# Placement of the next entry's first layer norm in the last head group's loop, and the waits before the output projection

A Trainium2 kernel in raw Bass, reviewed for correctness before it was run.

## The reference

~~~python
import numpy as np
import jax
import jax.numpy as jnp
def _softmax(x, axis=-1):
    return jax.nn.softmax(x, axis=axis)
def _gelu(x):
    return jax.nn.gelu(x, approximate=True)
def _silu(x):
    return jax.nn.silu(x)
def _sigmoid(x):
    return jax.nn.sigmoid(x)
def _layernorm(x, axis=-1, eps=1e-05):
    m = jnp.mean(x, axis=axis, keepdims=True)
    v = jnp.var(x, axis=axis, keepdims=True)
    return (x - m) / jnp.sqrt(v + eps)
def _scatter_add(tgt, idx, src, axis=0):
    return tgt.at[idx].add(src)
def _segment_sum(src, seg, n):
    return jax.ops.segment_sum(src, seg, n)
kernel_name = 'mk_adaln_d1_jaxref_r4_bde05e'
def setup_inputs(seed: int=0):
    np.random.seed(seed)
    _w = jnp.asarray
    def _L0_attn_setup():
        import jax, jax.numpy as jnp
        import numpy as np
        ROPE_THETA = 10000.0
        def _apply_rope(x, theta=ROPE_THETA):
            L, d_k = (x.shape[-2], x.shape[-1])
            inv_freq = 1.0 / theta ** (jnp.arange(0, d_k, 2, dtype=jnp.float32) / d_k)
            ang = jnp.arange(L, dtype=jnp.float32)[:, None] * inv_freq[None, :]
            ang = jnp.repeat(ang, 2, axis=-1)
            xr = x.reshape(x.shape[:-1] + (d_k // 2, 2))
            rot = jnp.stack((-xr[..., 1], xr[..., 0]), axis=-1).reshape(x.shape)
            return x * jnp.cos(ang) + rot * jnp.sin(ang)
        key = jax.random.key(seed)
        k1, k2, k3 = jax.random.split(key, 3)
        B, L, D = (2, 512, 512)
        std_qkv = np.sqrt(2.0 / (D + 3 * D)).astype(np.float32)
        std_o = np.sqrt(2.0 / (D + D)).astype(np.float32)
        return {'x': jax.random.normal(k1, (B, L, D), dtype=jnp.float32), 'W_qkv': jax.random.normal(k2, (3 * D, D), dtype=jnp.float32) * std_qkv, 'W_o': jax.random.normal(k3, (D, D), dtype=jnp.float32) * std_o}
    _L0_attn_in = _L0_attn_setup()
    def _L0_ffn_setup():
        import jax, jax.numpy as jnp
        import numpy as np
        TOP_K = 2
        key = jax.random.key(seed)
        k0, k1, k2, k3 = jax.random.split(key, 4)
        B, S, D, E, H = (4, 256, 512, 16, 256)
        x = jax.random.normal(k0, (B, S, D), jnp.float32) * 0.02
        Wg = jax.random.normal(k1, (E, D), jnp.float32) * 0.02
        balance_bias = jnp.zeros((E,), jnp.float32)
        W1 = jax.random.normal(k2, (E, D, H), jnp.float32) * 0.02
        W2 = jax.random.normal(k3, (E, H, D), jnp.float32) * 0.02
        return {'x': x, 'Wg': Wg, 'balance_bias': balance_bias, 'W1': W1, 'W2': W2}
    _L0_ffn_in = _L0_ffn_setup()
    _L0_c = _w((lambda *s: np.random.randn(*s).astype(np.float32) * 0.05)(4, 512))
    _L0_wmod = _w((lambda *s: np.random.randn(*s).astype(np.float32) * 0.05)(512, 6 * 512) * 512 ** (-0.5))
    _d = {'L0_attn_x': _L0_attn_in['x'], 'L0_attn_W_qkv': _L0_attn_in['W_qkv'], 'L0_attn_W_o': _L0_attn_in['W_o'], 'L0_ffn_Wg': _L0_ffn_in['Wg'], 'L0_ffn_balance_bias': _L0_ffn_in['balance_bias'], 'L0_ffn_W1': _L0_ffn_in['W1'], 'L0_ffn_W2': _L0_ffn_in['W2'], 'L0_c': _L0_c, 'L0_wmod': _L0_wmod}
    _x0 = _d['L0_attn_x']
    _d['L0_attn_x'] = jax.random.normal(jax.random.fold_in(jax.random.key(seed), 1), (4, 1024, 512), dtype=_x0.dtype)
    del _x0
    return _d
def reference(L0_attn_x, L0_attn_W_qkv, L0_attn_W_o, L0_ffn_Wg, L0_ffn_balance_bias, L0_ffn_W1, L0_ffn_W2, L0_c, L0_wmod):
    def _L0_attn_ref(x, W_qkv, W_o):
        import jax, jax.numpy as jnp
        import numpy as np
        ROPE_THETA = 10000.0
        def _apply_rope(x, theta=ROPE_THETA):
            L, d_k = (x.shape[-2], x.shape[-1])
            inv_freq = 1.0 / theta ** (jnp.arange(0, d_k, 2, dtype=jnp.float32) / d_k)
            ang = jnp.arange(L, dtype=jnp.float32)[:, None] * inv_freq[None, :]
            ang = jnp.repeat(ang, 2, axis=-1)
            xr = x.reshape(x.shape[:-1] + (d_k // 2, 2))
            rot = jnp.stack((-xr[..., 1], xr[..., 0]), axis=-1).reshape(x.shape)
            return x * jnp.cos(ang) + rot * jnp.sin(ang)
        B, L, D = x.shape
        H = 16
        dh = D // H
        qkv = jnp.einsum('bld,ed->ble', x, W_qkv)
        q, k, v = jnp.split(qkv, 3, axis=-1)
        q = q.reshape(B, L, H, dh).transpose(0, 2, 1, 3)
        k = k.reshape(B, L, H, dh).transpose(0, 2, 1, 3)
        v = v.reshape(B, L, H, dh).transpose(0, 2, 1, 3)
        q = _apply_rope(q)
        k = _apply_rope(k)
        scale = 1.0 / np.sqrt(dh).astype(np.float32)
        att = jnp.einsum('bhqd,bhkd->bhqk', q, k) * scale
        causal = jnp.tril(jnp.ones((L, L), dtype=bool))
        att = jnp.where(causal, att, -jnp.inf)
        p = jax.nn.softmax(att, axis=-1)
        y = jnp.einsum('bhqk,bhkd->bhqd', p, v)
        y = y.transpose(0, 2, 1, 3).reshape(B, L, D)
        return jnp.einsum('bld,ed->ble', y, W_o)
    def _L0_ffn_ref(x, Wg, balance_bias, W1, W2):
        import jax, jax.numpy as jnp
        import numpy as np
        TOP_K = 2
        B, S, D = x.shape
        E = Wg.shape[0]
        xf = x.reshape(-1, D)
        T = xf.shape[0]
        gate_logits = xf @ Wg.T
        gate_scores = jax.nn.sigmoid(gate_logits + balance_bias)
        topk_scores, topk_idx = jax.lax.top_k(gate_scores, TOP_K)
        topk_scores = topk_scores / (topk_scores.sum(-1, keepdims=True) + 1e-06)
        combine = jnp.zeros((T, E), xf.dtype).at[jnp.arange(T)[:, None], topk_idx].add(topk_scores)
        h = jax.nn.silu(jnp.einsum('td,edh->teh', xf, W1))
        out = jnp.einsum('teh,te,ehd->td', h, combine, W2)
        return out.reshape(B, S, D)
    x = L0_attn_x
    mod = (_silu(L0_c) @ L0_wmod).reshape(L0_c.shape[0], 6, 1, -1)
    sa, ca, ga, sb, cb, gb = (mod[:, 0], mod[:, 1], mod[:, 2], mod[:, 3], mod[:, 4], mod[:, 5])
    ga = (2 * (ga >= 0) - 1) * jnp.maximum(jnp.abs(ga), 0.25)
    gb = (2 * (gb >= 0) - 1) * jnp.maximum(jnp.abs(gb), 0.25)
    h = _layernorm(x, axis=-1) * (1 + ca) + sa
    x = x + ga * _L0_attn_ref(h, L0_attn_W_qkv, L0_attn_W_o)
    h = _layernorm(x, axis=-1) * (1 + cb) + sb
    x = x + gb * _L0_ffn_ref(h, L0_ffn_Wg, L0_ffn_balance_bias, L0_ffn_W1, L0_ffn_W2)
    return x
_drawn_inputs = setup_inputs
def setup_inputs(seed=0):
    import zlib
    import numpy as np
    out = dict(_drawn_inputs(seed))
    spreads = {'L0_ffn_balance_bias': (0.0, 0.8)}
    factors = {'L0_attn_W_qkv': 3.076,
     'L0_attn_W_o': 2.773,
     'L0_ffn_Wg': 4.448,
     'L0_ffn_W1': 4.239,
     'L0_ffn_W2': 4.152}
    for name, (base, spread) in spreads.items():
        noise = np.random.default_rng([zlib.crc32(name.encode()), seed]).standard_normal(out[name].shape)
        drawn = base * np.exp(spread * noise) if base else spread * noise
        out[name] = jnp.asarray(drawn.astype(out[name].dtype))
    for name, factor in factors.items():
        out[name] = (out[name] * factor).astype(out[name].dtype)
    return out
~~~

## The kernel before

This version passed the check below.

Parts that the change does not touch are left out, as marked.

~~~python
import concourse.bass as bass
from concourse import mybir
from contextlib import ExitStack
B, L, D, H = 4, 1024, 512, 16
DH = D // H
E, F = 16, 256
P = 128
NT = L // P
TT = B * NT
C = D // P
HG = 4
G = H // HG
QC = 512
NQC = L // QC
EPS = 1e-5
SCALE = 1.0 / float(DH) ** 0.5
PARTS = 3 * DH
MROW = PARTS
ST_TILES = sum(2 * 4 * (qc + 1) for qc in range(NQC))
SLOTS = -(-(2 * B * L + E * (P - 1)) // P)
assert SLOTS % 4 == 0
SA, CA, GA, SB, CB, GB = range(6)
def adaln_block(nc, x, w_qkv_t, w_o_t, wg_t, bal, w1, w2, c_t, w_mod, ident, masks, rope, k_ones,
# ... lines 24 to 26 left out
    ALU, ACT, AX = mybir.AluOpType, mybir.ActivationFunctionType, mybir.AxisListType
    ds = bass.ds
    mod_dram = nc.dram_tensor("mod_dram", [6, B, D], f32, kind="Internal").ap()
    w_dram = nc.dram_tensor("w_dram", [2, G, P, C, 384], f32, kind="Internal").ap()
    x1_dram = nc.dram_tensor("x1_dram", [TT, P, D], f32, kind="Internal").ap()
    h2_dram = nc.dram_tensor("h2_dram", [TT * P, D], f32, kind="Internal").ap()
    x_tiles = x.rearrange("b (t p) d -> (b t) p d", p=P)
    ctx = ExitStack()
    with ctx:
        def sem(name):
            return ctx.enter_context(nc.semaphore(name))
# ... lines 38 to 41 left out
        def keep(name, shape, dt=f32):
            return ctx.enter_context(nc.sbuf_tensor(name, shape, dt))
        ident_f = keep("ident_f", [P, P])
        logits = keep("logits", [P, TT, E])
        with ExitStack() as part:
            def sb(name, shape, dt=f32):
                return part.enter_context(nc.sbuf_tensor(name, shape, dt))
# ... lines 49 to 83 left out
            ring = part.enter_context(nc.psum_tensor("ring", [P, 2, 512], f32))
            pair = part.enter_context(nc.psum_tensor("pair", [P, 2, 2, 512], f32))
            y_ps = part.enter_context(nc.psum_tensor("y_ps", [P, QC], f32))
            den_ps = part.enter_context(nc.psum_tensor("den_ps", [P, QC], f32))
# ... lines 88 to 185 left out
                            dve.wait_ge(mod_step, step)
                            nc.vector.scalar_tensor_tensor(out=row, in0=sign, scalar=-1.0, in1=size,
                                                           op0=ALU.add, op1=ALU.mult).then_inc(mod_ready, 1)
                @block.tensor
                def _(pe):
                    pe.wait_ge(silu_step, 4)
                    for k in range(6):
                        pe.wait_ge(raw_mod_in[k % 2], 16 * (k // 2 + 1))
                        if k >= 2:
                            pe.wait_ge(mod_ready, k - 1)
                        for c in range(C):
                            mm = nc.tensor.matmul(ring[0:B, k % 2, :], c_den[:, c, :], raw_mod[k % 2][:, c, :],
                                                  start=(c == 0), stop=(c == C - 1))
                        mm.then_inc(mod_ps, 1)
            PRIMED = 1
            mod1_in, mod2_in = sem("mod1_in"), sem("mod2_in")
            w_parts_in = [sem("w_parts_in0"), sem("w_parts_in1")]
            x_in_s = [sem(f"x_in{k}") for k in range(4)]
            stat_step, rstd_step, rstd_ready = sem("stat_step"), sem("rstd_step"), sem("rstd_ready")
            stat_ready, x_hat_ready, h_ready = sem("stat_ready"), sem("x_hat_ready"), sem("h_ready")
            ht_ps, ht_hi, ht_lo = sem("ht_ps"), sem("ht_hi"), sem("ht_lo")
            qkv_ps, rope_terms, v_ready = sem("qkv_ps"), sem("rope_terms"), sem("v_ready")
            roped, hi_ready, k_hi_ready, parts_ready = sem("roped"), sem("hi_ready"), sem("k_hi_ready"), sem("parts_ready")
            stack_ps, stack_ready = sem("stack_ps"), sem("stack_ready")
            s_ps, s_read, max_step, max_cols, max_rows, max_in = (
                sem("s_ps"), sem("s_read"), sem("max_step"), sem("max_cols"), sem("max_rows"), sem("max_in"))
            st_ps, exp_ready, pv_done, y_taken, den_step, y_ready = (
                sem("st_ps"), sem("exp_ready"), sem("pv_done"), sem("y_taken"), sem("den_step"), sem("y_ready"))
            o_ps, o_gated, x1_ready = sem("o_ps"), sem("o_gated"), sem("x1_ready")
            res_in = [sem(f"res_in{k}") for k in range(4)]
            stat2_step, stat2_ready, rstd2_step, rstd2_ready = (
                sem("stat2_step"), sem("stat2_ready"), sem("rstd2_step"), sem("rstd2_ready"))
            x_hat2, h2_ready = sem("x_hat2"), sem("h2_ready")
            h2t_ps, h2t_ready, logit_ps, logit_ready = (
                sem("h2t_ps"), sem("h2t_ready"), sem("logit_ps"), sem("logit_ready"))
            x1_out = [sem("x1_out0"), sem("x1_out1")]
            h2_out = [sem("h2_out0"), sem("h2_out1")]
            MAXES = [(h, qt, kc) for qt in range(NT) for h in range(HG) for kc in range(qt // 4 + 1)]
            NM = len(MAXES)
            PAIRS = [(qc, kt, hp) for qc in range(NQC) for kt in range(4 * (qc + 1)) for hp in range(2)]
            NP = len(PAIRS)
            PROJECT_AT = {t: t for t in range(NT)}
            TURN_AT = {t + 2: t for t in range(NT)}
            FIRST_MAX, LAST_MAX = NT + 2, NP - 3
            MAXES_AT = [range((n - FIRST_MAX) * NM // (LAST_MAX + 1 - FIRST_MAX),
                              (n + 1 - FIRST_MAX) * NM // (LAST_MAX + 1 - FIRST_MAX))
                        if FIRST_MAX <= n <= LAST_MAX else range(0) for n in range(NP)]
            NORM_AT = {3 * t + 1: t for t in range(NT)}
            NORM2_STEPS = NT + 3
            def entries(eng, body):
                with eng.Fori(0, B - 1) as b:
                    body(b, True)
                body(B - 1, False)
            def first_group(eng, b):
                return b * G if isinstance(b, int) else eng.snap(b * G)
            def uses_of(n):
                return (([("stack", 2 * TURN_AT[n])] if n in TURN_AT else [])
                        + ([("qkv", PROJECT_AT[n])] if n in PROJECT_AT else [])
                        + ([("stack", 2 * TURN_AT[n] + 1)] if n in TURN_AT else [])
                        + [("max", u) for u in MAXES_AT[n]])
            RING = [use for n in range(NP) for use in uses_of(n)]
            BANK = {use: k % 2 for k, use in enumerate(RING)}
            assert len(RING) % 2 == 0
            with nc.Block() as block:
                @block.sync
                def _(sp):
                    def load_w(b, g):
                        for k in range(2):
                            sp.dma_start(w_parts[:, g % 2, k, :, :].bitcast(f32), w_dram[k, g, :, :, :])\
                                .then_inc(w_parts_in[g % 2], 16)
                    for primed in (max_in, *x1_out, *h2_out):
                        sp.sem_inc(primed, PRIMED)
                    def load_entry(b, first):
                        if not first:
                            sp.wait_ge(h_ready, b * NT)
                            sp.wait_ge(x1_ready, PRIMED + (b - 1) * NT)
                        for k in (SA, CA):
                            sp.dma_start(mod_b[:, k, :], mod_dram[k, ds(b, 1), :].to_broadcast([P, D]))\
                                .then_inc(mod1_in, 16)
                        for t in range(NT):
                            if t >= 4:
                                sp.wait_ge(x_hat_ready, b * NT + t - 3)
                            sp.dma_start(x_in[:, t % 4, :], x_tiles[ds(b * NT + t, 1), :, :].squeeze(0))\
                                .then_inc(x_in_s[t % 4], 16)
                            if t == 3 and first:
                                sp.wait_ge(w_lo_out, 16 * 2 * G)
                                sp.wait_ge(w_hi_out, 16 * G)
                                load_w(0, 0)
                    load_entry(0, True)
                    def entry(b, more):
                        sp.wait_ge(h2_ready, PRIMED + b * NT)
                        for k in (GA, SB, CB):
                            sp.dma_start(mod_b[:, k, :], mod_dram[k, ds(b, 1), :].to_broadcast([P, D]))\
                                .then_inc(mod2_in, 16)
                        for g in range(G):
                            if g + 1 < G or more:
                                sp.wait_ge(qkv_ps, PRIMED + (b * G + g) * NT)
                                load_w(b, (g + 1) % G)
                            sp.wait_ge(max_rows, 4 * (b * G + g) + 4)
                            sp.dma_start(stack_t[MROW:MROW + 2 * HG, g % 2, 0, :, :].bitcast(f32),
                                         max_row[MROW:MROW + 2 * HG, :].unsqueeze(1).to_broadcast([2 * HG, HG, L]))\
                                .then_inc(max_in, 16)
                        if more:
                            load_entry(b + 1, False)
                        for t in range(NT + 2):
                            if t < NT:
                                if t < 4:
                                    sp.wait_ge(x_hat_ready, (b + 1 + int(more)) * NT)
                                else:
                                    sp.wait_ge(x1_ready, PRIMED + b * NT + t - 3)
# ... lines 296 to 310 left out
                def _(dve):
                    for primed in (x1_ready, s_read, y_ready, h2_ready):
                        dve.sem_inc(primed, PRIMED)
                    def first_norm(b, t):
                        def statistics(t):
                            if t >= 2:
# ... lines 317 to 345 left out
                    for t in range(NT + 1):
                        first_norm(0, t)
                    def rope(i, t):
                        dve.wait_ge(qkv_ps, PRIMED + i * NT + t + 1)
# ... lines 350 to 364 left out
                        width = min((qt + 1) * P - kc * 512, 512)
                        dst = neg_max2[:, qt - 4, h:h + 1] if kc else neg_max[:, qt, h:h + 1]
                        dve.wait_ge(s_ps, i * NM + u + 1)
                        nc.vector.tensor_reduce(dst, ring[:, BANK["max", u], 0:width], AX.X, ALU.max, negate=True)\
                            .then_inc(s_read, 1)
                    def max_to_rows(b, i):
                        dve.wait_ge(s_read, PRIMED + i * NM + NM)
                        nc.vector.tensor_tensor(neg_max[:, NT // 2:NT, :], neg_max[:, NT // 2:NT, :],
                                                neg_max2[:, :, :], ALU.min).then_inc(max_step, 1)
                        dve.wait_ge(max_step, 3 * i + 1)
                        nc.vector.tensor_copy(max_tok[:, :, 0:2 * HG:2].bitcast(f32r), neg_max[:, :, :])\
                            .then_inc(max_step, 1)
                        dve.wait_ge(max_step, 3 * i + 2)
                        nc.vector.tensor_tensor(max_tok[:, :, 1:2 * HG:2], neg_max[:, :, :],
                                                max_tok[:, :, 0:2 * HG:2], ALU.subtract).then_inc(max_step, 1)
                        dve.wait_ge(max_step, 3 * i + 3)
                        dve.wait_ge(max_in, PRIMED + 16 * i)
                        for k in range(2):
                            dve.wait_ge(x1_out[k], PRIMED + 16 * b * (NT // 2))
                        for q in range(4):
                            nc.vector.transpose(
                                max_row[MROW:P, :].rearrange("p (t q n) -> p t q n", q=4, n=32)[:, :, q, :],
                                max_tok[32 * q:32 * q + 32, :, :]).then_inc(max_rows, 1)
                    def normalise(i, g, qc):
                        part_of_y = y_t[:, g, qc * QC:(qc + 1) * QC]
                        dve.wait_ge(y_taken, PRIMED + 3 * (i * NQC + qc + 1))
                        nc.vector.reciprocal(r_den[:, :], r_den[:, :]).then_inc(den_step, 1)
                        dve.wait_ge(den_step, i * NQC + qc + 1)
                        nc.vector.tensor_tensor(part_of_y, part_of_y, r_den[:, :], ALU.mult).then_inc(y_ready, 1)
                    def prepare(b, i, n):
                        for kind, u in uses_of(n):
                            if kind == "qkv":
                                rope(i, u)
                            elif kind == "max":
                                maximum(i, u)
                        if n == LAST_MAX:
                            max_to_rows(b, i)
                    for n in range(NP):
                        prepare(0, 0, n)
                    def entry(b, more):
                        i0 = first_group(dve, b)
                        for g in range(G):
                            for n in range(NP):
                                if g + 1 < G:
                                    prepare(b, i0 + g + 1, n)
                                if n in (NT, NP - 1):
                                    normalise(i0 + g, g, int(n == NP - 1))
                                if g == G - 1 and more and n in NORM_AT:
                                    first_norm(b + 1, NORM_AT[n])
                        if more:
                            first_norm(b + 1, NT)
                        def residual(t):
                            dve.wait_ge(o_ps, b * NT + t + 1)
                            if t >= 2:
                                dve.wait_ge(x1_out[t % 2], PRIMED + 16 * (b * (NT // 2) + t // 2))
                                dve.wait_ge(x_hat2, b * NT + t - 1)
                            else:
                                dve.wait_ge(x1_out[t % 2], PRIMED + 16 * (b * (NT // 2)))
                            nc.vector.tensor_tensor(x1[:, t % 2, :], o_acc[t % 2], mod_b[:, GA, :], ALU.mult)\
                                .then_inc(o_gated, 1)
                            dve.wait_ge(res_in[t % 4], 16 * (b * (NT // 4) + t // 4 + 1))
                            dve.wait_ge(o_gated, b * NT + t + 1)
                            nc.vector.tensor_tensor(x1[:, t % 2, :], x1[:, t % 2, :], x_in[:, t % 4, :], ALU.add)\
                                .then_inc(x1_ready, 1)
                            dve.wait_ge(x1_ready, PRIMED + b * NT + t + 1)
                            if t >= 2:
                                dve.wait_ge(rstd2_ready, b * NT + t - 1)
                            nc.vector.bn_stats(stats[:, t % 2, :], x1[:, t % 2, :]).then_inc(stat2_step, 1)
                            wait_apart(dve, stat2_step, b * NT + t + 1)
                            nc.vector.bn_aggr(mean_var[:, t % 2, :], stats[:, t % 2, :]).then_inc(stat2_ready, 1)
                        dve.wait_ge(mod2_in, 48 * (b + 1))
                        def second_norm(k):
                            if k < NT:
                                residual(k)
                            if not 1 <= k <= NT:
                                return
                            t = k - 1
                            if t >= 2:
                                dve.wait_ge(h2_out[t % 2], PRIMED + 16 * (b * (NT // 2) + t // 2))
                                dve.wait_ge(h2t_ps, b * NT + t - 1)
                            nc.vector.scalar_tensor_tensor(out=x_hat_2[:, t % 2, :], in0=x1[:, t % 2, :],
                                                           scalar=mean_var[:, t % 2, 0:1], in1=mod_b[:, CB, :],
                                                           op0=ALU.subtract, op1=ALU.mult).then_inc(x_hat2, 1)
                            dve.wait_ge(rstd2_ready, b * NT + t + 1)
                            dve.wait_ge(x_hat2, b * NT + t + 1)
                            nc.vector.scalar_tensor_tensor(out=x_hat_2[:, t % 2, :], in0=x_hat_2[:, t % 2, :],
                                                           scalar=rstd[:, t % 2, 1:2], in1=mod_b[:, SB, :],
                                                           op0=ALU.mult, op1=ALU.add).then_inc(h2_ready, 1)
                        for n in range(NP if more else NORM2_STEPS):
                            if n < NORM2_STEPS:
                                second_norm(n)
                            if more:
                                prepare(b + 1, i0 + G, n)
                    entries(dve, entry)
                @block.gpsimd
                def _(pool):
                    def inverse_deviation(b, t, got, step, done):
                        wait_apart(pool, got, b * NT + t + 1)
                        nc.gpsimd.tensor_scalar(rstd[:, t % 2, 0:1], mean_var[:, t % 2, 1:2], EPS, None, ALU.add)\
                            .then_inc(step, 1)
                        pool.wait_ge(step, b * NT + t + 1)
                        nc.gpsimd.tensor_tensor(rstd[:, t % 2, 1:2], rstd[:, t % 2, 0:1], neg_half[:, :], ALU.pow)\
                            .then_inc(done, 1)
                    def first_norm(b):
                        for t in range(NT):
                            inverse_deviation(b, t, stat_ready, rstd_step, rstd_ready)
                    def split(i, t):
                        qk = rope_a[:, t % 2, :].rearrange("p (s h d) -> p s h d", s=2, d=DH)
                        out_q = parts_tok[:, t % 2, 0, :, :].rearrange("p h (s d) -> p h s d", d=DH)
                        out_k = parts_tok[:, t % 2, 1, :, :].rearrange("p h (s d) -> p h s d", d=DH)
                        pool.wait_ge(rope_terms, 3 * (i * NT + t + 1))
                        nc.gpsimd.tensor_tensor(rope_a[:, t % 2, :], rope_a[:, t % 2, :], rope_b[:, t % 2, :],
                                                ALU.add).then_inc(roped, 1)
                        wait_apart(pool, roped, i * NT + t + 1)
                        if t >= 2:
                            wait_apart(pool, stack_ps, 2 * (i * NT + t - 1))
                        nc.gpsimd.tensor_copy(out_q[:, :, 0:2, :].bitcast(f32r),
                                              qk[:, 0, :, :].unsqueeze(2).to_broadcast([P, HG, 2, DH]))\
                            .then_inc(hi_ready, 1)
                        pool.wait_ge(hi_ready, i * NT + t + 1)
                        nc.gpsimd.tensor_tensor(out_q[:, :, 2, :], qk[:, 0, :, :],
                                                out_q[:, :, 0, :], ALU.subtract)\
                            .then_inc(parts_ready, 1)
                        pool.wait_ge(k_hi_ready, i * NT + t + 1)
                        nc.gpsimd.tensor_tensor(out_k[:, :, 1, :], qk[:, 1, :, :],
                                                out_k[:, :, 0, :], ALU.subtract)\
                            .then_inc(parts_ready, 1)
                    first_norm(0)
                    for t in range(NT):
                        split(0, t)
                    def entry(b, more):
                        i0 = first_group(pool, b)
                        for g in range(1, G):
                            for t in range(NT):
                                split(i0 + g, t)
                        if more:
                            first_norm(b + 1)
                        for n in range(NP if more else NORM2_STEPS):
                            if n < NT:
                                inverse_deviation(b, n, stat2_ready, rstd2_step, rstd2_ready)
                            if more and n in PROJECT_AT:
                                split(i0 + G, PROJECT_AT[n])
                    entries(pool, entry)
                @block.scalar
                def _(act):
                    for primed in (exp_ready, logit_ready, y_taken):
                        act.sem_inc(primed, PRIMED)
                    def first_norm(b, t):
                        act.wait_ge(ht_ps, b * NT + t + 1)
                        nc.scalar.copy(h_hi[:, :, t * P:t * P + P],
                                       ring[:, t % 2, :].rearrange("p (c n) -> p c n", c=C)).then_inc(ht_hi, 1)
                    act.wait_ge(w_lo_out, 16 * 2 * G)
                    for t in range(NT):
                        first_norm(0, t)
                    def stack_part(i, g, t, s):
                        act.wait_ge(stack_ps, 2 * (i * NT + t) + s + 1)
# ... lines 521 to 542 left out
                    for n in range(NP):
                        prepare(0, 0, n)
                    def entry(b, more):
                        i0 = first_group(act, b)
                        def exponentials(i, g, n):
# ... lines 548 to 550 left out
                            if n >= 2:
                                act.wait_ge(pv_done, i * NP + n - 1)
                            if g == 0 and n == 0:
                                for k in range(2):
                                    act.wait_ge(h2_out[k], PRIMED + 16 * b * (NT // 2))
                            nc.scalar.activation(probs[:, n % 2, :, q0:QC], pair[:, n % 2, :, q0:QC], ACT.Exp,
                                                 scale=SCALE).then_inc(exp_ready, 1)
                        def take_output(i, g, qc):
                            last = sum(1 for p in PAIRS if p[0] <= qc)
                            act.wait_ge(pv_done, i * NP + last)
                            act.wait_ge(y_ready, PRIMED + i * NQC + qc)
                            if g == 0 and qc == 0:
                                act.wait_ge(x1_ready, PRIMED + b * NT)
                            for k in range(2):
                                nc.scalar.copy(r_den[64 * k:64 * k + 64, :], den_ps[64 - 64 * k:128 - 64 * k, :])\
                                    .then_inc(y_taken, 1)
                            nc.scalar.copy(y_t[:, g, qc * QC:(qc + 1) * QC], y_ps[:, :]).then_inc(y_taken, 1)
                        for g in range(G):
                            for n in range(NP):
# ... lines 570 to 572 left out
                                if n in (NT, NP - 1):
                                    take_output(i0 + g, g, int(n == NP - 1))
                                if g == G - 1 and more and n in NORM_AT:
                                    first_norm(b + 1, NORM_AT[n])
                        def second_norm(k):
                            t, u = k - 2, k - 3
# ... lines 579 to 584 left out
                            if u >= 0:
                                act.wait_ge(logit_ps, b * NT + u + 1)
                                nc.scalar.copy(logits[:, ds(b * NT + u, 1), :].squeeze(1), pair[:, u % 2, 1, 0:E])\
                                    .then_inc(logit_ready, 1)
                        for n in range(NP if more else NORM2_STEPS):
                            if n < NORM2_STEPS:
                                second_norm(n)
                            if more:
                                prepare(i0 + G, 0, n)
                    entries(act, entry)
                @block.tensor
                def _(pe):
                    pe.sem_inc(qkv_ps, PRIMED)
                    def first_norm(b, t, first):
                        pe.wait_ge(h_ready, b * NT + t + 1)
                        if t >= 2:
                            pe.wait_ge(ht_lo, b * NT + t - 1)
                        elif t == 0 and not first:
                            pe.wait_ge(s_read, PRIMED + b * G * NM)
                        for c in range(C):
# ... lines 605 to 607 left out
                    for t in range(NT):
                        first_norm(0, t, True)
                    def bank_free(i, use):
                        k = RING.index(use) - 2
# ... lines 612 to 666 left out
                    def entry(b, more):
                        wait_apart(pe, x1_ready, PRIMED + b * NT)
                        i0 = first_group(pe, b)
                        def score_columns(i, g, n, j):
                            qc, kt, hp = PAIRS[n]
                            q0 = max(0, kt * P - qc * QC)
                            diagonal = kt * P >= qc * QC
                            if n == 0 and j == 0:
                                pe.wait_ge(max_in, PRIMED + 16 * i + 16)
                                pe.wait_ge(v_ready, (i + 1) * NT)
                                if g == 0:
                                    pe.wait_ge(logit_ready, PRIMED + b * NT)
                            if j == 0:
                                pe.wait_ge(exp_ready, PRIMED + i * NP + max(n - 1, 0))
                            h = 2 * hp + j
                            mm = nc.tensor.matmul(pair[:, n % 2, j, q0:QC],
                                                  stack_t[:, g % 2, 1, h, kt * P:kt * P + P],
                                                  stack_t[:, g % 2, 0, h, qc * QC + q0:(qc + 1) * QC],
                                                  start=True, stop=not diagonal)
                            if diagonal:
                                mm = nc.tensor.matmul(pair[:, n % 2, j, q0:q0 + P], ident_b[:, :],
                                                      masks_b[:, 1, :], start=False, stop=True)
                            if j == 1:
                                mm.then_inc(st_ps, 1)
                        def values(i, g, n):
                            qc, kt, hp = PAIRS[n]
                            q0 = max(0, kt * P - qc * QC)
                            first, last = kt == 0, kt == 4 * qc + 3
                            pe.wait_ge(exp_ready, PRIMED + i * NP + n + 1)
                            if kt == 0 and hp == 0:
                                pe.wait_ge(y_taken, PRIMED + 3 * (i * NQC + qc))
                            for j in range(2):
                                at = 32 * (2 * hp + j)
                                nc.tensor.matmul(y_ps[at:at + 32, q0:QC], v_tok[:, g % 2, kt, 2 * hp + j, :],
                                                 probs[:, n % 2, j, q0:QC], start=first, stop=last)
                            for j in range(2):
                                at = (32 * (2 * hp + j) + 64) % P
                                mm = nc.tensor.matmul(den_ps[at:at + 32, q0:QC], ones[:, :],
                                                      probs[:, n % 2, j, q0:QC], start=first, stop=last)
                            mm.then_inc(pv_done, 1)
                        for g in range(G):
                            for n in range(NP):
                                uses = uses_of(n) if g + 1 < G else []
                                pieces = [lambda: score_columns(i0 + g, g, n, 0), lambda: score_columns(i0 + g, g, n, 1)]
                                if n >= 1:
                                    pieces.append(lambda: values(i0 + g, g, n - 1))
                                if n == 0 and uses:
                                    prepare(b, i0 + g + 1, g + 1, uses.pop(0))
                                for k in range(max(len(uses), len(pieces))):
                                    if k < len(pieces):
                                        pieces[k]()
                                    if k < len(uses):
                                        prepare(b, i0 + g + 1, g + 1, uses[k])
                                if g == G - 1 and more and n in NORM_AT:
                                    first_norm(b + 1, NORM_AT[n], False)
                            values(i0 + g, g, NP - 1)
                        pe.wait_ge(y_ready, PRIMED + (b + 1) * G * NQC)
                        if more:
                            pe.wait_ge(ht_lo, (b + 2) * NT)
                        def logits_of(t):
                            pe.wait_ge(h2t_ready, b * NT + t + 1)
                            if t >= 2:
                                pe.wait_ge(logit_ready, PRIMED + b * NT + t - 1)
                            for c in range(C):
                                mm = nc.tensor.matmul(pair[:, t % 2, 1, 0:E], h2_t[:, t % 2, c, :], w_gate[:, c, :],
                                                      start=(c == 0), stop=(c == C - 1))
                            mm.then_inc(logit_ps, 1)
                        def second_norm(t):
                            if t < NT:
                                if t >= 2:
                                    pe.wait_ge(o_gated, b * NT + t - 1)
                                for g in range(G):
                                    mm = nc.tensor.matmul(o_acc[t % 2], y_t[:, g, t * P:t * P + P], w_out[:, g, :],
                                                          start=(g == 0), stop=(g == G - 1))
                                mm.then_inc(o_ps, 1)
                            if 2 <= t < NT + 2:
                                u = t - 2
                                pe.wait_ge(h2_ready, PRIMED + b * NT + u + 1)
                                if u >= 2:
                                    pe.wait_ge(h2t_ready, b * NT + u - 1)
                                for c in range(C):
                                    mm = nc.tensor.transpose(pair[:, u % 2, 0, c * P:c * P + P],
                                                             x_hat_2[:, u % 2, c * P:c * P + P], ident_f[:, :])
                                mm.then_inc(h2t_ps, 1)
                            if t >= 3:
                                logits_of(t - 3)
                        for n in range(NP if more else NORM2_STEPS):
                            if n < NORM2_STEPS:
                                second_norm(n)
                            if more:
                                for use in uses_of(n):
                                    prepare(b + 1, i0 + G, 0, use)
                    entries(pe, entry)
        y_dram = nc.dram_tensor("y_dram", [SLOTS * P, D], f32, kind="Internal").ap()
        with ExitStack() as part:
            def sb(name, shape, dt=f32):
                return part.enter_context(nc.sbuf_tensor(name, shape, dt))
            def ps(name, shape):
                return part.enter_context(nc.psum_tensor(name, shape, f32))
            TE = TT * E
            w1_sb = sb("w1_sb", [P, E, C, F])
            w2_sb = sb("w2_sb", [P, E, F // P, D])
            slot_of = sb("slot_of", [P, TT, 2], i32)
            weight = sb("weight", [P, TT, 2])
            expert_of = sb("expert_of", [1, SLOTS], i32)
            tokens = sb("tokens", [P, SLOTS], i32)
            gb_b = sb("gb_b", [P, B, D])
            w_in = [sem("w1_in"), sem("w2_in")]
            tab_in, filled, gb_in = sem("tab_in"), sem("filled"), sem("gb_in")
            r_dve, r_act, r_pe, pos_ready, r_last = (
                sem("r_dve"), sem("r_act"), sem("r_pe"), sem("pos_ready"), sem("r_last"))
            row_selected, tile_selected, ids_ps = sem("row_selected"), sem("tile_selected"), sem("ids_ps")
            with ExitStack() as inner:
                def tmp(name, shape, dt=f32):
                    return inner.enter_context(nc.sbuf_tensor(name, shape, dt))
                bal_b = tmp("bal_b", [P, E])
                count = tmp("count", [P, P])
# ... lines 784 to 810 left out
                before_ps = inner.enter_context(nc.psum_tensor("before_ps", [P, E, TT], f32))
                all_ps = inner.enter_context(nc.psum_tensor("all_ps", [P, E, TT], f32))
                tok_ps = inner.enter_context(nc.psum_tensor("tok_ps", [P, SLOTS], f32))
                with nc.Block() as block:
# ... lines 815 to 832 left out
                    def _(pe):
# ... lines 834 to 840 left out
                        for t in range(TT):
                            pe.wait_ge(row_selected, t + 1)
                            pe.wait_ge(tile_selected, 3 * t + 3)
                            for k in range(2):
                                mm = nc.tensor.matmul(tok_ps[:, :], sel_row[:, t % 4, k, :], sel_tile[:, t % 4, k, :],
                                                      start=(t == 0 and k == 0), stop=(t == TT - 1 and k == 1))
                            mm.then_inc(ids_ps, 1)
                    @block.gpsimd
# ... lines 849 to 944 left out
            with ExitStack() as inner:
                def ips(name, shape):
                    return inner.enter_context(nc.psum_tensor(name, shape, f32))
# ... lines 948 to 951 left out
                LAST = 3
# ... lines 953 to 1154 left out
def kernel(**inputs):
# ... lines 1156 to 1161 left out
    aps = {name: nc.dram_tensor(name, a.shape, _mybir.dt.from_np(a.dtype), kind="ExternalInput").ap()
           for name, a in arrays.items()}
    out = nc.dram_tensor("out", [B, L, D], _mybir.dt.float32, kind="ExternalOutput").ap()
# ... lines 1165 to 1168 left out
~~~

## The change

The first norm of entry b+1 is interleaved with the attention steps of the last head group of entry b. The change makes VectorE reach each norm tile two steps before TensorE and ScalarE take it up, so that the transposes find `h` ready instead of stalling the score stream. It also splits the wait ahead of the output projection. The accumulators need only have been read out (`y_taken`), and the first four token tiles need only the first query half normalised, so projection can start while the last half is still being scaled.

~~~diff
--- before.py
+++ after.py
@@ -229,9 +229,10 @@
             FIRST_MAX, LAST_MAX = NT + 2, NP - 3
             MAXES_AT = [range((n - FIRST_MAX) * NM // (LAST_MAX + 1 - FIRST_MAX),
                               (n + 1 - FIRST_MAX) * NM // (LAST_MAX + 1 - FIRST_MAX))
                         if FIRST_MAX <= n <= LAST_MAX else range(0) for n in range(NP)]
-            NORM_AT = {3 * t + 1: t for t in range(NT)}
+            NORM_AT = {3 * t + 2: t for t in range(NT)}
+            NORM_LEAD = 2
             NORM2_STEPS = NT + 3
             def entries(eng, body):
                 with eng.Fori(0, B - 1) as b:
                     body(b, True)
@@ -408,10 +409,10 @@
                                 if g + 1 < G:
                                     prepare(b, i0 + g + 1, n)
                                 if n in (NT, NP - 1):
                                     normalise(i0 + g, g, int(n == NP - 1))
-                                if g == G - 1 and more and n in NORM_AT:
-                                    first_norm(b + 1, NORM_AT[n])
+                                if g == G - 1 and more and n + NORM_LEAD in NORM_AT:
+                                    first_norm(b + 1, NORM_AT[n + NORM_LEAD])
                         if more:
                             first_norm(b + 1, NT)
                         def residual(t):
                             dve.wait_ge(o_ps, b * NT + t + 1)
@@ -431,9 +432,8 @@
                                 dve.wait_ge(rstd2_ready, b * NT + t - 1)
                             nc.vector.bn_stats(stats[:, t % 2, :], x1[:, t % 2, :]).then_inc(stat2_step, 1)
                             wait_apart(dve, stat2_step, b * NT + t + 1)
                             nc.vector.bn_aggr(mean_var[:, t % 2, :], stats[:, t % 2, :]).then_inc(stat2_ready, 1)
-                        dve.wait_ge(mod2_in, 48 * (b + 1))
                         def second_norm(k):
                             if k < NT:
                                 residual(k)
                             if not 1 <= k <= NT:
@@ -449,8 +449,9 @@
                             dve.wait_ge(x_hat2, b * NT + t + 1)
                             nc.vector.scalar_tensor_tensor(out=x_hat_2[:, t % 2, :], in0=x_hat_2[:, t % 2, :],
                                                            scalar=rstd[:, t % 2, 1:2], in1=mod_b[:, SB, :],
                                                            op0=ALU.mult, op1=ALU.add).then_inc(h2_ready, 1)
+                        dve.wait_ge(mod2_in, 48 * (b + 1))
                         for n in range(NP if more else NORM2_STEPS):
                             if n < NORM2_STEPS:
                                 second_norm(n)
                             if more:
@@ -719,9 +720,9 @@
                                         prepare(b, i0 + g + 1, g + 1, uses[k])
                                 if g == G - 1 and more and n in NORM_AT:
                                     first_norm(b + 1, NORM_AT[n], False)
                             values(i0 + g, g, NP - 1)
-                        pe.wait_ge(y_ready, PRIMED + (b + 1) * G * NQC)
+                        pe.wait_ge(y_taken, PRIMED + 3 * (b + 1) * G * NQC)
                         if more:
                             pe.wait_ge(ht_lo, (b + 2) * NT)
                         def logits_of(t):
                             pe.wait_ge(h2t_ready, b * NT + t + 1)
@@ -732,8 +733,10 @@
                                                       start=(c == 0), stop=(c == C - 1))
                             mm.then_inc(logit_ps, 1)
                         def second_norm(t):
                             if t < NT:
+                                if t % (NT // NQC) == 0:
+                                    pe.wait_ge(y_ready, PRIMED + (b + 1) * G * NQC - (NQC - 1 - t // (NT // NQC)))
                                 if t >= 2:
                                     pe.wait_ge(o_gated, b * NT + t - 1)
                                 for g in range(G):
                                     mm = nc.tensor.matmul(o_acc[t % 2], y_t[:, g, t * P:t * P + P], w_out[:, g, :],
~~~

## The check

The check is the build for the chip, then a run in the instruction-level simulator with its race detector on. The run must end, and the outputs must be finite and agree with the reference within bounds. The ways it can end:

A. it passes
B. a data race: two accesses to the same memory (SBUF, PSUM or DRAM) that nothing orders, a PSUM bank conflict among them
C. a semaphore race: a wait that different increments can meet, or an increment or clear that is not ordered with a wait and can change what the wait sees
D. deadlock or hang: instructions wait on each other for ever, whether the build finds the cycle, the simulator stops, or the run times out
E. NaN or inf turns up in an output or on the way
F. wrong values: finite, but they differ from the reference by more than the check allows
G. a read of memory that was never written or still holds another tile's data, or an access out of bounds
H. the build refuses the kernel: no space, an operand or instruction that the hardware rules do not allow, or a check of the builder such as low-precision accumulation
I. the chip stops the program with an error

## The review, before the run

**Step placement.** NP = 8 + 16 = 24 and NT = 8. `NORM_AT = {3 * t + 2: t ...}` has keys 2, 5, …, 23, all below NP. VectorE tests `n + NORM_LEAD in NORM_AT`, so it runs at n = 0, 3, …, 21. All eight tiles occur on all three engines.

In the last group VectorE has no `prepare`, and `normalise` sits at n = 8 and 23. Its stream is fn0, fn1, fn2, normalise 0, fn3–fn7, normalise 1, fn8, exactly as before. Only TensorE and ScalarE move, by one step.

**Deadlock at the end of the group (least trusted).**
- TensorE now does `first_norm(b + 1, 7, False)` at n = 23, just before `values(i0 + g, g, NP - 1)`.
- ScalarE at n = 23 runs `take_output(1)` before its tile 7. That waits for `pv_done` of step 23, hence for TensorE's tile 7 and for `h_ready` of tile 7.
- If VectorE raised that `h_ready` only in `first_norm(b + 1, NT)`, after normalise 1, this would be a cycle.
- The body of VectorE's `first_norm` is not shown. In the old order TensorE took tile 7 at n = 22, also ahead of values(23), with the same VectorE stream. That late `h_ready` would have hung the old version too, and it passed. So `h_ready` of tile 7 comes in step 7, before normalise 1.
- `ht_lo` of tile 7 can be left to fn8. ScalarE's tile 7 follows `take_output(1)`, which does not need normalise 1; its `y_ready` wait is for normalise 0. There is no cycle.

**Deadlock around n = 8.** `take_output(0)` waits for values(7), issued before TensorE's tile 2. VectorE's fn2 needs at most tile 1 work from n = 5, or tile 2 work that waits for nothing in normalise 0. This is safe under either reading of the hidden body.

**Ring banks.** In the last group `uses` is empty, so only the norm uses `ring`. Tile 0 waits for `s_read`; tiles from 2 on wait for `ht_lo` of t-2, raised at n = 3t-3 or earlier. Projection of the next entry still follows `pe.wait_ge(ht_lo, (b + 2) * NT)`.

**Lost ordering.** TensorE steps 3t+2 no longer follow `h_ready` of tile t. They touch `pair`, `probs`, `y_ps` and `den_ps`, each with its own `exp_ready` or `y_taken` wait. Likewise `take_output` keeps its `pv_done` and `y_ready` waits.

**Accumulators.** The bank count is ring 2 + pair 4 + y 1 + den 1 = 8. The transposes and logits use `pair`, and the interleaved `prepare` uses `ring`. So `o_acc`, whose definition is hidden, should be `y_ps` and `den_ps`. Their only attention reader is ScalarE's `take_output`, three increments each. The wait `PRIMED + 3 * (b + 1) * G * NQC` is 24(b+1)+1, every readout through this entry. `normalise` touches only `r_den` and `y_t`, both SBUF.

**y_t.** For t = 0 the wait is 1 + 8(b+1) - 1: all normalisations but the last, which is (g = 3, qc = 1). Tiles 0–3 read columns 0–511, and qc = 0 is finished for all four groups. For t = 4 the subtraction is zero and all are required. The one still in flight writes columns 512–1023, disjoint from what TensorE reads. When `more` holds, the `ht_lo` wait already covers all of it.

**Semaphores.** `y_ready` has VectorE alone as producer and `y_taken` ScalarE alone, priming included. Increments come in order, with no clear added.

**Other items.**
- The `mod2_in` wait only moves past a function definition; it still precedes the loop.
- `x_hat_2`, which appears to share storage with `probs`, is written after an `o_ps` wait, itself after values(23).
- No shape, dtype or arithmetic changes.
- The new register expressions use forms already present, such as `48 * (b + 1)` and subtraction of an int.

Chances: A 91, B 3, C 1, D 3, E 0.3, F 0.7, G 0.3, H 0.5, I 0.2.
Forecast: A

## The result

The version passed the check.

## Which parts matter

Each of these was run through the same check:

- the change without its part at lines 435 to 435 (from `dve.wait_ge(mod2_in, 48 * (b + 1))`) of the kernel before: passed the check
- the change without its part at lines 453 to 453 (from `for n in range(NP if more else NORM2_STEPS):`) of the kernel before: passed the check
- the change without its part at lines 723 to 723 (from `pe.wait_ge(y_ready, PRIMED + (b + 1) * G * NQC)`) of the kernel before: passed the check

## Why

**Trip counts.** NP is 24 and NT is 8. `NORM_AT = {3 * t + 2: t for t in range(NT)}` gives the keys 2 to 23. `n + NORM_LEAD in NORM_AT` gives VectorE n = 0 to 21. All eight tiles occur on all three engines. Both ends are tight: one step later puts tile 7 at 24, outside the loop, and a lead of 3 puts tile 0 at -1. A missing tile should leave a count short, `h_ready` at TensorE's last tile or `ht_lo` ahead of the projection (not run; the bodies are partly hidden).

**Order on each engine.** VectorE keeps its old stream: tiles 0 to 2, normalisation 0 at n = 8, tiles 3 to 7, normalisation 1 at n = 23, then `first_norm(b + 1, NT)`. TensorE's and ScalarE's tiles each come one step later. On ScalarE two of them also change places with `take_output`: tiles 2 and 7 now come after it at n = 8 and n = 23; before, they came ahead of it.

**The end of the group.** In code order at n = 23:
- TensorE has tile 7, then `values(i0 + g, g, NP - 1)` after the loop.
- ScalarE has `take_output`, then its copy of tile 7.
- VectorE has tile 7 at n = 21, then normalisation 1.

`take_output` waits for the last `pv_done`, so it waits for TensorE to pass tile 7, which needs `h_ready` of tile 7. Had VectorE raised that only after normalisation 1, which waits for this `take_output`, there would be a cycle. The version before had the same VectorE order, and TensorE's tile 7 also came ahead of the last `values`. It passed, so `h_ready` must come earlier. Of the normalisations, `take_output` itself needs those up to the previous one: `act.wait_ge(y_ready, PRIMED + i * NQC + qc)`.

**The step n = 8.** TensorE issues values of step 7 before tile 2. ScalarE's `take_output` needs only those values and an older `y_ready`. So it finishes, and ScalarE reaches tile 2.

**Accumulators.** `pe.wait_ge(y_taken, PRIMED + 3 * (b + 1) * G * NQC)` is 1 + 24(b + 1): eight readouts of three copies per entry. The normalisation touches `r_den` and `y_t` only. If `o_acc` lies in `y_ps` and `den_ps`, as the bank count suggests, this orders the last reads before the projection's writes. With no `y_taken` wait, the t = 0 wait on `y_ready` would cover readouts only up to (g = 3, qc = 0). The last readout could then overlap the projection, at least in the final entry, which has no `ht_lo` wait (not run).

**`y_t`.** At t = 0 the count is 1 + 8(b + 1) - 1. That leaves out only (g = 3, qc = 1), which writes columns 512 to 1023, while tiles 0 to 3 read columns 0 to 511. At t = 4 the subtraction is zero. Both counts have other waits behind them. The last `take_output` waits for the same `y_ready` count as t = 0 does, so the `y_taken` wait already implies it. At t = 4 TensorE also waits for `o_gated` of tile 2, which VectorE issues after normalisation 1.

**The runs with a part left out.** Restoring the full `y_ready` wait passed, as expected: every normalisation waits on `y_taken`, so the stricter wait implies the new one. Leaving out the deletion at line 435 doubles the `mod2_in` wait. Leaving out the insertion at line 453 while the deletion stands takes the printed wait away altogether, and that passed too; nothing printed shows which other ordering stood in for it. These runs show that no one of the three parts is needed to pass this check. None tests the lead or the split `y_ready` wait alone. Where `o_acc` lies and the body of VectorE's `first_norm` remain inferred.

## On a chip

TensorE may now write the projection's accumulators while VectorE still scales the last query half. The PSUM page of the Trainium skill says that two engines on one bank and quadrant at once raise an error and can corrupt data, so a clean run rests on that scaling touching SBUF only and on the `y_taken` wait. `normalise` names only `r_den` and `y_t`, and the four printed PSUM tensors take all eight banks. Keep the `mod2_in` wait, although a version without it passed: the DMA page of the Trainium skill says that completion is not FIFO per issuing engine, so a later DMA's completion need not show that an earlier one has landed. Nothing shown tells whether the new order is faster on a chip.

## The review in hindsight

The forecast of A was right. The deciding step was to compare the engine streams before and after. The review saw that VectorE's order was unchanged and used the earlier pass to settle when `h_ready` of tile 7 must be raised. That closed the one plausible cycle without the omitted body. Its counts for `y_taken` and `y_ready`, and the disjoint columns of `y_t`, closed the split wait.

Two points are thinner than they read. "When `more` holds, the `ht_lo` wait already covers all of it" needs `ht_lo` of tile 7 to come after normalisation 1, while the review had said only that it "can be left to fn8". The split wait is sound without this, so nothing depended on it. At n = 8 the review treated VectorE and TensorE, but did not say that ScalarE's `take_output` and tile 2 change places. The printed waits of `take_output` make that swap harmless.

## What to carry to other kernels

When interleaved work moves by a step, write out each engine's stream before and after, and look for pairs that swap on one engine; for each swap, follow what the work now in front waits for. Check that the shifted indices still fall inside the loop at both ends. When one wait is split in two, name the resource each half protects and count both: here the PSUM readout goes by `y_taken`, and the half of `y_t` being read goes by `y_ready`. A version known to pass can settle the order inside code that is not in view, provided the part relied on did not change.
